# Two-layer graph aggregation, masked graph attention, hop and framelet convolutions

A Trainium2 kernel in raw Bass, and a series of changes to it. Each change is traced through the code, then its result is given.

The kernel streams a 4096 by 4096 adjacency matrix as transposed fp16 high and low tiles and multiplies it with feature chunks in six `product` passes, two of them before the attention layer and four after it. The attention layer runs over 32 blocks of 128 rows, with four heads per block and eight steps of 512 columns per head. In `phase` the tensor engine issues scores, weight transposes and value products, the scalar engine takes exponentials and copies, the vector engine masks scores and finishes each block; in a loop of its own the Pool engine stages rows and builds masks in two slots of `maskb`. Score tiles rotate over PSUM banks 0 and 1, turned weights over banks 2 to 5, and banks 6 and 7 serve the per-block side work. Hand-written semaphores order everything, with `Count.link` making the vector engine wait for its own instruction before the next dependent one.

## The inputs

The reference program's inputs, by name, type and shape:

~~~text
x: float32 [4096, 128]
adj: float32 [4096, 4096]
L0_gnn_W1: float32 [128, 128]
L0_gnn_b1: float32 [128]
L0_gnn_W2: float32 [128, 128]
L0_gnn_b2: float32 [128]
L1_gnn_Wq: float32 [128, 128]
L1_gnn_bq: float32 [128]
L1_gnn_Wk: float32 [128, 128]
L1_gnn_bk: float32 [128]
L1_gnn_Wv: float32 [128, 128]
L1_gnn_bv: float32 [128]
L1_gnn_Ws: float32 [128, 128]
L1_gnn_bs: float32 [128]
L1_gnn_Wb: float32 [384, 1]
L2_gnn_W: float32 [128, 128]
L2_gnn_b: float32 [128]
L3_gnn_d_list: float32 [3, 4096]
L3_gnn_weight: float32 [128, 128]
L3_gnn_filt: float32 [3, 4096]
L3_gnn_bias: float32 [128]
~~~

## The kernel

This version passes the check below. Parts that the changes do not touch are left out, as marked.

~~~python
from contextlib import ExitStack
import concourse.bass as bass
from concourse import mybir
from concourse.alu_op_type import AluOpType as ALU
ds = bass.ds
N, F, P = 4096, 128, 128
NB = N // P
CH = 512
BPC = CH // P
NCH = N // CH
TQ = 4
TC = NB // TQ
K_NEAR = 4
HEADS, C = 4, 32
JD = 3
LN_EPS = 1e-5
SPLIT = 64.0
MASKED = -1e30
ATT_SCALE = 1.0 / float(C) ** 0.5
GRP = 1024
NG = N // GRP
EXP = 1024
STEPS = NB // 4
DVE_STEPS = [1, 4, 6]
ACT_STEPS = [t for t in range(STEPS) if t not in DVE_STEPS]
S_RING = 2
T_RING = 4
LAG = 3
K_AGG1, K_AGG2, K_HOP1, K_HOP2, K_FRM1, K_FRM2 = range(6)
class Count:
    def __init__(self, eng, sem):
        self.eng, self.sem, self.base, self.turn, self.n = eng, sem, 0, None, 0
    def link(self, ins):
        self.n += 1
        ins.then_inc(self.sem, 1)
        self.eng.wait_ge(self.sem, self.value())
    def value(self):
        if self.turn is None:
            return self.base + self.n
        i, first, per_turn = self.turn
        return i * per_turn + (self.base + self.n - first * per_turn)
    def enter(self, i, first, per_turn):
        self.base, self.n, self.turn = self.base + self.n, 0, (i, first, per_turn)
    def leave(self, turns):
        _, _, per_turn = self.turn
        assert self.n == per_turn, (self.n, per_turn)
        self.base, self.n, self.turn = self.base + turns * per_turn, 0, None
def graph_layers_kernel(nc, x, adj, W1, b1, W2, b2, Wq, bq, Wk, bk, Wv, bv, Ws, bs, Wb, Wh, bh,
                        d_list, Wf, filt, bf, out):
    f32, bf16, f16, u32 = mybir.dt.float32, mybir.dt.bfloat16, mybir.dt.float16, mybir.dt.uint32
    ACT = mybir.ActivationFunctionType
    X_AX = mybir.AxisListType.X
    adjT = nc.dram_tensor("adjT_tiles", (NCH * TQ * P, 2 * TC * CH), f16).ap()
    gtab = nc.dram_tensor("scaled_x_rows", (N, F), f32).ap()
    ctx = ExitStack()
    with ctx:
        def sb(name, shape, dt=f32):
            return ctx.enter_context(nc.sbuf_tensor(name, shape, dt))
        def sem(name):
            return ctx.enter_context(nc.semaphore(name))
        RES = TQ - 1
        xres = sb("xres", [P, NB * F])
        XA = sb("XA", [P, NB * F])
# ... lines 64 to 113 left out
        e_c, e_q = e_cq[:, 0:CH], e_cq[:, CH:2 * CH]
        e_sum = sb("e_sum", [P, BPC])
        e_var = sb("e_var", [P, BPC])
        e_std = sb("e_std", [P, BPC])
        oc = sb("oc", [P, 2, CH])
        xst = sb("xst", [P, 2, F])
        xTst = sb("xTst", [P, 2, P])
        q_full = sb("q_full", [P, 2, P])
        q_hi = sb("q_hi", [P, 2, P], f16)
# ... lines 123 to 132 left out
        cat_t = oc[:, 0, 0:3 * F]
        gate_z = sb("gate_z", [P, 1])
        gate_e = sb("gate_e", [P, 1])
        gate_b = sb("gate_b", [P, 1])
        att = sb("att", [P, F])
        xr_new = oc[:, 1, 0:F]
        o_sum = oc[:, 1, F:2 * F]
        st6 = sb("st6", [P, 6])
        mv = sb("mv", [P, 2])
        a_std = sb("a_std", [P, 1])
        a_rstd = sb("a_rstd", [P, 1])
        PS = ctx.enter_context(nc.psum_tensor("PS", [P, 8 * CH], f32))
        def bank(b):
            return PS[:, b * CH:(b + 1) * CH]
        R2h = R2[:, :].bitcast(f16)
        zT = [R2h[:, 0:N], R2h[:, N:2 * N]]
        scaled_x = R2[:, N:2 * N]
        XA16 = XA[:, :].bitcast(f16)
        XB16 = maskb[:, :, :].rearrange("p s n -> p (s n)").bitcast(f16)
        op_A = [XA16[:, 0:N], XA16[:, N:2 * N]]
# ... lines 153 to 158 left out
        V = XA
        W_1, W_2, W_H, W_F, W_Q, W_K, W_V, W_S = (w_sb[:, i, :] for i in range(8))
        B_1, B_2, B_H, B_F, B_V, B_S = (bias_sb[:, i, :] for i in range(6))
        weight_of = [W_1, W_2, W_H, W_H, W_F, ident[:, :]]
        operand_of = [op_A, op_A, op_A, op_B, op_A, op_B]
        def by_block(ap):
            return ap.rearrange("p (b f) -> p b f", f=F)
        def over_blocks(vec):
            return vec.unsqueeze(1).to_broadcast([P, BPC, F])
        def over_features(vec, n=BPC, f=F):
            return vec.unsqueeze(2).to_broadcast([P, n, f])
        consts_in = sem("consts_in")
        made = sem("made")
# ... lines 172 to 216 left out
        v_taken = sem("v_taken")
        k_ready = sem("k_ready")
        k_halved = sem("k_halved")
        k_stacked = sem("k_stacked")
        mask_rows_in = sem("mask_rows_in")
        mask_ready = sem("mask_ready")
        xst_ready = sem("xst_ready")
        xT_turned = sem("xT_turned")
        xT_copied = sem("xT_copied")
        xr_taken = sem("xr_taken")
        q_ready = sem("q_ready")
        q_halved = sem("q_halved")
        q_stacked = sem("q_stacked")
        s_ready = sem("s_ready")
        s_taken = sem("s_taken")
        max_ready = sem("max_ready")
        exp_done = sem("exp_done")
        pt_ready = sem("pt_ready")
        pt_by_act = sem("pt_by_act")
        pt_by_dve = sem("pt_by_dve")
        o_ready = sem("o_ready")
        o_copied = sem("o_copied")
        o_turned = sem("o_turned")
        gate_in = sem("gate_in")
        gate_exp = sem("gate_exp")
        avar_ready = sem("avar_ready")
        astd_ready = sem("astd_ready")
        att_done = sem("att_done")
        passed = sem("passed")
        act_link = sem("act_link")
        dve_link = sem("dve_link")
        def loads_before(k, q):
            return NCH * k if k <= K_HOP1 or q >= RES else NCH * K_HOP1 + (NCH - 1) * (k - K_HOP1)
        def is_kept(k, q):
            return k >= K_HOP1 and q < RES
        N_CONSTS = 0
        consts = []
        consts.append((by_block(xres[:, :]), x.rearrange("(b p) f -> p b f", p=P)))
        for i, w in enumerate((W1, W2, Wh, Wf, Wq, Wk, Wv, Ws)):
            consts.append((w_sb[:, i, :], w))
# ... lines 257 to 264 left out
        N_CONSTS = 16 * len(consts)
        N_MADE = 14
        def apart(eng):
            eng.sem_inc(passed, 1)
        block = ctx.enter_context(nc.Block())
        @block.sync
        def _(sp):
# ... lines 272 to 274 left out
            def load_rows(j, q):
                src = adj[ds(j * CH, CH), q * TC * P:(q + 1) * TC * P]
                sp.dma_start(tiles[:, q % 2, :].rearrange("p (b m) -> p b m", b=BPC),
                             src.rearrange("(b p) m -> p b m", p=P)).then_inc(rows_in[q % 2], 16)
# ... lines 279 to 290 left out
            def load_tile(j, q):
                sp.dma_start(tiles16[:, q, :, :, :].rearrange("p a c n -> p (a c n)"),
                             adjT[ds((j * TQ + q) * P, P), :]).then_inc(tile_in[q], 16)
            def slot_free(k, j, q):
                if q < RES:
                    sp.wait_ge(tile_used[q], j + (loads_before(k, q) - (1 if is_kept(k, q) else 0)))
                else:
                    sp.wait_ge(y_ready, j + NCH * k)
            def load_rest(k):
                with sp.Fori(1, NCH) as j:
                    for q in range(TQ):
                        slot_free(k, j, q)
                        apart(sp)
                        load_tile(j, q)
# ... lines 305 to 322 left out
            def load_mask_rows(b):
                sp.dma_start(adj_rows[:, :], adj[ds(b * P, P), :]).then_inc(mask_rows_in, 16)
            sp.wait_ge(att_done, 1)
            load_mask_rows(0)
            with sp.Fori(1, NB) as b:
# ... lines 328 to 330 left out
            def keep_tile(q):
                sp.dma_start(kept[q].rearrange("p a c n -> p (a c n)"), adjT[q * P:(q + 1) * P, :])\
                    .then_inc(kept_in[q], 16)
# ... lines 334 to 346 left out
        def _(pool):
            pool.memset(ident[:, :], 0.0).then_inc(made, 1)
            pool.wait_ge(made, 1)
            pool.affine_select(out=ident[:, :], in_=ident[:, :], compare_op=ALU.not_equal, fill=1.0,
                               base=0, pattern=[[-1, P]], channel_multiplier=1).then_inc(made, 1)
            fills = [(eps_ln, LN_EPS), (zero1, 0.0), (neg_half, -0.5 * SPLIT ** 2), (ones3, 1.0)]
            fills += [(lo_q[C * r:C * (r + 1)], -1.0 if r >= 2 else 0.0) for r in range(4)]
            fills += [(lo_k[C * r:C * (r + 1)], -1.0 if r % 2 else 0.0) for r in range(4)]
            for n, (t, value) in enumerate(fills):
                pool.wait_ge(made, n + 2)
                pool.memset(t[:, :], value).then_inc(made, 1)
            pool.wait_ge(table_out, 16)
            def gather(b, s):
                pool.tensor_copy(idx_st[:, s, :], near_idx[:, ds(b * K_NEAR, K_NEAR)])\
                    .then_inc(idx_staged, 1)
                pool.wait_ge(idx_staged, b + 1)
                apart(pool)
                for n in range(K_NEAR):
                    pool.indirect_dma_start(
                        out=gat[:, s, n, :], out_offset=None, in_=gtab[:, :],
                        in_offset=bass.IndirectOffsetOnAxis(ap=idx_st[:, s, n:n + 1], axis=0),
                    ).then_inc(rows_gathered[s], 16)
            gather(0, 0)
            gather(1, 1)
            with pool.Fori(1, NB // 2) as i:
                for s in range(2):
                    b = i * 2 + s
                    pool.wait_ge(u_ready, b - 1)
                    pool.wait_ge(rows_gathered[s], i * (16 * K_NEAR))
                    gather(b, s)
            pool.wait_ge(k_stacked, NCH * HEADS)
            def stage_x(b, s):
                pool.tensor_copy(xst[:, s, :], xres[:, ds(b * F, F)]).then_inc(xst_ready, 1)
            def mask(b, s):
                pool.wait_ge(mask_rows_in, b * 16 + 16)
                apart(pool)
                pool.tensor_scalar(maskb[:, s, :], adj_rows[:, :], 0.0, MASKED, ALU.is_equal, ALU.mult)\
                    .then_inc(mask_ready, 1)
            for s in range(2):
                stage_x(s, s)
            mask(1, 1)
            with pool.Fori(1, NB // 2) as i:
                for s in range(2):
                    b = i * 2 + s
                    pool.wait_ge(xT_turned, b - 1)
                    stage_x(b, s)
                    pool.wait_ge(s_taken, (b - 1) * (HEADS * STEPS))
                    mask(b, s)
        @block.tensor
        def _(pe):
# ... lines 397 to 400 left out
            def turn_tile(j, q, first):
                pe.wait_ge(rows_in[q % 2], j * 32 + 16 * (q // 2 + 1))
                for c in range(TC):
                    if not first:
                        pe.wait_ge(bank_split, j * (TQ * TC) + ((q - 1) * TC + c + 1))
                    for b in range(BPC):
                        src = tiles[:, q % 2, (b * TC + c) * P:(b * TC + c + 1) * P]
                        ins = pe.transpose(PS[:, c * CH + b * P:c * CH + (b + 1) * P], src, ident[:, :])
                    ins.then_inc(bank_turned, 1)
            def turn_chunk(j, first):
                for q in range(TQ):
                    turn_tile(j, q, first and q == 0)
# ... lines 413 to 416 left out
            def product(k):
                X = operand_of[k]
# ... lines 419 to 442 left out
                def weigh(j, s, fresh=False):
                    if not fresh:
                        pe.wait_ge(e_taken, j + first_c)
                    pe.wait_ge(y_copied, j + (first_c + 1))
                    for b in range(BPC):
                        ins = pe.matmul(bank(2 + s)[:, b * P:(b + 1) * P], yT_sb[:, s, b * P:(b + 1) * P],
                                        weight_of[k], start=True, stop=True)
                    ins.then_inc(e_ready, 1)
                def turn_z(j, s):
                    pe.wait_ge(z_ready, j + 1)
                    for b in range(BPC):
                        ins = pe.transpose(bank(4 + s)[:, b * P:(b + 1) * P],
                                           zc[:, s, b * P:(b + 1) * P], ident[:, :])
                    ins.then_inc(zT_turned, 1)
                def sum_z(j, s):
                    pe.wait_ge(zT_ready, j + 1)
                    pe.matmul(PS[0:JD, 6 * CH:7 * CH], neg_half[:, :], sqz[:, s, :], start=True,
                              stop=True).then_inc(sq_ready, 1)
                def add_near(j, s):
                    pe.wait_ge(u_ready, j * BPC + BPC)
                    for b in range(BPC):
                        ins = pe.matmul(bank(s)[:, b * P:(b + 1) * P], near_u[:, s * BPC + b, :],
                                        ident[:, :], start=False, stop=(b == BPC - 1),
                                        skip_group_check=True)
                    ins.then_inc(y_ready, 1)
# ... lines 468 to 510 left out
            def kv_chunk(j, s, first):
# ... lines 512 to 517 left out
                if not first:
                    pe.wait_ge(v_taken, j - 1)
                for b in range(BPC):
                    ins = pe.matmul(bank(6 + s)[:, b * P:(b + 1) * P], yT_sb[:, s, b * P:(b + 1) * P],
                                    W_V, start=True, stop=True)
                ins.then_inc(v_ready, 1)
                for h in range(HEADS):
                    if not (first and s == 0):
                        pe.wait_ge(k_halved, j * HEADS + (h + 1 - HEADS))
                    pe.matmul(bank(h), wk4[:, h, :, :].rearrange("p r c -> p (r c)"), yT_sb[:, s, :],
                              start=True, stop=True).then_inc(k_ready, 1)
            pe.wait_ge(att_done, 1)
            kv_chunk(0, 0, True)
            kv_chunk(1, 1, True)
            with pe.Fori(1, NCH // 2) as i:
                kv_chunk(i * 2, 0, False)
                kv_chunk(i * 2 + 1, 1, False)
            pe.wait_ge(k_stacked, NCH * HEADS)
            pe.wait_ge(v_taken, NCH)
            def turn_x(b, s, m):
                pe.wait_ge(xst_ready, b + 1)
                pe.transpose(bank(m)[:, 0:P], xst[:, s, :], ident[:, :]).then_inc(xT_turned, 1)
            def queries(b, s, pr, m):
                if pr == 0:
                    pe.wait_ge(xT_copied, b + 1)
                    pe.matmul(bank(m)[:, 0:F], xTst[:, s, :], W_S, start=True, stop=True)
                else:
                    pe.wait_ge(q_halved, b * 2 + 1)
                for hh in range(2):
                    o = P + hh * P
                    ins = pe.matmul(bank(m)[:, o:o + P],
                                    wq4[:, 2 * pr + hh, :, :].rearrange("p r c -> p (r c)"),
                                    xTst[:, s, :], start=True, stop=True)
                ins.then_inc(q_ready, 1)
            def scores(v, qb, s, h, t, first):
                if t == 0 and h % 2 == 0:
                    pe.wait_ge(q_stacked, qb * 2 + (h // 2 + 1))
                if not (first and t < S_RING):
                    pe.wait_ge(s_taken, v * STEPS + (t - S_RING + 1))
                pe.matmul(bank(t % S_RING), qst[:, s, h, :], kst[:, h, t * CH:(t + 1) * CH],
                          start=True, stop=True).then_inc(s_ready, 1)
            def turn_weights(v, h, t):
                if t % (EXP // CH) == 0:
                    pe.wait_ge(exp_done, v * (N // EXP) + (t // (EXP // CH) + 1))
                for r in range(4):
                    col = (4 * t + r) * P
                    ins = pe.transpose(bank(S_RING + t % T_RING)[:, r * P:(r + 1) * P],
                                       att_w[h][:, col:col + P], ident[:, :])
                ins.then_inc(pt_ready, 1)
            def weigh_values(b, s, v, h, t, prev, prevprev):
                if t in ACT_STEPS:
                    pe.wait_ge(pt_by_act, v * len(ACT_STEPS) + (ACT_STEPS.index(t) + 1))
                else:
                    pe.wait_ge(pt_by_dve, v * len(DVE_STEPS) + (DVE_STEPS.index(t) + 1))
                if t == 0 and h == 0 and prev:
                    if prevprev:
                        pe.wait_ge(gate_in, b - 1)
# ... lines 575 to 585 left out
            def turn_out(b, m, asked):
                pe.wait_ge(o_copied, b + 1)
                if asked:
                    pe.wait_ge(q_halved, b * 2 + 6)
                for h in range(HEADS):
                    ins = pe.transpose(bank(m)[:, h * P:(h + 1) * P], oTs[:, h, :], ident[:, :])
                ins.then_inc(o_turned, 1)
            def phase(b, s, h, prev, prevprev, nxt):
                v = b * HEADS + h
                for t in range(STEPS):
                    if t >= LAG:
                        weigh_values(b, s, v, h, t - LAG, prev, prevprev)
                    elif h > 0:
                        weigh_values(b, s, v - 1, h - 1, STEPS + t - LAG, prev, prevprev)
                    elif prev:
                        weigh_values(b - 1, 1 - s, v - 1, HEADS - 1, STEPS + t - LAG, True, True)
                    turn_weights(v, h, t)
                    if h < 2 or nxt:
                        scores(v + 2, b if h < 2 else b + 1, s if h < 2 else 1 - s, (h + 2) % HEADS,
                               t, False)
                    if nxt and h == 0 and t == 5:
                        if prev:
                            pe.wait_ge(o_copied, b)
                        else:
                            pe.wait_ge(q_halved, 2)
                        turn_x(b + 1, 1 - s, 7 - s)
                    if nxt and h == 1 and t % 4 == 0:
                        queries(b + 1, 1 - s, t // 4, 7 - s)
                    if prev and h == 2 and t == 0:
                        turn_out(b - 1, 7 - s, nxt)
            turn_x(0, 0, 7)
            queries(0, 0, 0, 7)
            queries(0, 0, 1, 7)
            for v in range(2):
# ... lines 620 to 633 left out
            turn_out(NB - 1, 7, False)
            pe.wait_ge(att_done, NB + 1)
            for k in (K_HOP1, K_HOP2, K_FRM1, K_FRM2):
                product(k)
        @block.scalar
        def _(act):
            chain = Count(act, act_link)
            act.wait_ge(made, N_MADE)
            def store_tile(t, q):
                act.wait_ge(bank_split, t * TC + TC)
                act.dma_start(adjT[ds(t * P, P), :],
                              tiles16[:, 2 + q % 2, :, :, :].rearrange("p a c n -> p (a c n)"))\
                    .then_inc(adjT_out[q % 2], 16)
            def copy_tile(j, q, first, fresh):
                if not fresh:
                    act.wait_ge(adjT_out[q % 2], j * 32 + 16 * (q // 2))
                for c in range(TC):
                    act.wait_ge(bank_turned, j * (TQ * TC) + (q * TC + c + 1))
                    act.activation(tiles16[:, 2 + q % 2, 0, c, :], bank(c), ACT.Copy, scale=SPLIT)\
                        .then_inc(bank_copied, 1)
                    if c == TC // 2 and not first:
                        store_tile(j * TQ + (q - 1), q - 1)
# ... lines 656 to 661 left out
            act.wait_ge(deg_ready, 2)
            act.activation(deg[:, :], rowsum[:, :], ACT.Sqrt, bias=zero1[:, :]).then_inc(deg_root, 1)
            def product(k):
                first_c = NCH * k
                def chunk(j, s, n_ln, n_sw):
                    act.wait_ge(y_ready, j + (first_c + 1))
                    act.activation(yT_sb[:, s, :], bank(s), ACT.Copy, scale=1.0 / SPLIT ** 2)\
                        .then_inc(y_copied, 1)
                    if k == K_AGG1:
                        act.wait_ge(zT_turned, j + 1)
                        act.activation(zT[0][:, ds(j * CH, CH)], bank(4 + s), ACT.Copy, scale=SPLIT)\
                            .then_inc(act_link, 1)
                        act.activation(sqz[:, s, :], bank(4 + s), ACT.Square, bias=zero1[:, :])\
                            .then_inc(act_link, 1)
                        act.wait_ge(act_link, j * 2 + 2)
                        act.sem_inc(zT_ready, 1)
                    if k in (K_HOP1, K_HOP2):
                        act.wait_ge(swish_in, j + (n_sw + 1))
                        act.activation(e_exp[:, :], e_t[:, :], ACT.Exp, scale=-1.0, bias=zero1[:, :])\
                            .then_inc(swish_exp, 1)
                    if k in (K_AGG2, K_HOP2, K_FRM2):
                        act.wait_ge(var_ready, j + (n_ln + 1))
                        act.activation(e_std[:, :], e_var[:, :], ACT.Sqrt, scale=1.0 / F,
                                       bias=eps_ln[:, :]).then_inc(std_ready, 1)
                    if k == K_FRM2:
                        act.wait_ge(out_ready, j + 1)
                        act.dma_start(out[ds(j * CH, CH), :].rearrange("(b p) f -> p b f", p=P),
                                      by_block(oc[:, s, :])).then_inc(out_stored[s], 16)
                n_ln = {K_AGG2: 0, K_HOP2: NCH, K_FRM2: 2 * NCH}.get(k)
                n_sw = {K_HOP1: 0, K_HOP2: NCH}.get(k)
                with act.Fori(0, NCH // 2) as i:
                    for s in range(2):
                        chunk(i * 2 + s, s, n_ln, n_sw)
            product(K_AGG1)
            def keys(b, s, first):
                if not first:
                    act.wait_ge(near_found, b - 1)
                for g in range(NG):
                    act.wait_ge(keys_ready, b * NG + (g + 1))
                    act.activation(key_rows[s][:, g * GRP:(g + 1) * GRP], PS[:, g * GRP:(g + 1) * GRP],
                                   ACT.Copy).then_inc(keys_copied, 1)
# ... lines 703 to 709 left out
            act.wait_ge(d_near, 1)
            act.activation(near_t[:, :], near_s[:, :], ACT.Sqrt, bias=zero1[:, :]).then_inc(s_near, 1)
            act.wait_ge(s_near, 1)
            act.activation(near_s[:, :], near_t[:, :], ACT.Exp, scale=-0.5, bias=zero1[:, :])\
                .then_inc(s_near, 1)
            act.wait_ge(deg2_ready, 1)
            act.activation(deg[:, :], rdeg2[:, :], ACT.Sqrt, bias=zero1[:, :]).then_inc(deg2_root, 1)
            act.wait_ge(x_ready[K_AGG2], NCH)
            act.dma_start(gtab.rearrange("(b p) f -> p b f", p=P), by_block(scaled_x))\
                .then_inc(table_out, 16)
            product(K_AGG2)
            def kv_chunk(j, s, first):
# ... lines 722 to 725 left out
                for h in range(HEADS):
                    r = h % 2
                    act.wait_ge(k_ready, j * HEADS + (h + 1))
                    if not (first and s == 0 and h < 2):
                        act.wait_ge(k_stacked, j * HEADS + (h - 1))
                    act.activation(pts[r], bank(h), ACT.Identity, bias=bk4[:, h:h + 1],
                                   scale=SPLIT)\
                        .then_inc(act_link, 1)
                    act.activation(khi[:, r, :], bank(h), ACT.Identity, bias=bk4[:, h:h + 1],
                                   scale=SPLIT)\
                        .then_inc(k_halved, 1)
            khi = maskb[:, 0, 0:2 * CH].bitcast(f16).rearrange("p (r n) -> p r n", r=2)
            kv_chunk(0, 0, True)
            kv_chunk(1, 1, True)
            with act.Fori(1, NCH // 2) as i:
                kv_chunk(i * 2, 0, False)
                kv_chunk(i * 2 + 1, 1, False)
            def copy_xT(b, s, m):
                act.wait_ge(xT_turned, b + 1)
                act.activation(xTst[:, s, :], bank(m)[:, 0:P], ACT.Copy).then_inc(xT_copied, 1)
            def halve_queries(b, s, pr, m, first):
                act.wait_ge(q_ready, b * 2 + (pr + 1))
                if pr == 0:
                    act.wait_ge(xr_taken, b + 1)
                if not (first and pr == 0):
                    act.wait_ge(q_stacked, b * 2 + pr)
                for hh in range(2):
                    h = 2 * pr + hh
                    src = bank(m)[:, P + hh * P:P + (hh + 1) * P]
                    act.activation(q_full[:, hh, :], src, ACT.Identity, bias=bq4[:, h:h + 1],
                                   scale=SPLIT)\
                        .then_inc(act_link, 1)
                    ins = act.activation(q_hi[:, hh, :], src, ACT.Identity, bias=bq4[:, h:h + 1],
                                   scale=SPLIT)
                ins.then_inc(q_halved, 1)
            def exponentials(v, s, h, i):
                if i == 0:
                    act.wait_ge(max_ready, v + 1)
                w = att_w[h][:, i * EXP:(i + 1) * EXP]
                act.activation(w, w, ACT.Exp, bias=nbias[:, h:h + 1], scale=ATT_SCALE / SPLIT ** 2,
                               accum_out=den[:, s, h, i:i + 1]).then_inc(exp_done, 1)
            def copy_turned(v, t):
                act.wait_ge(pt_ready, v * STEPS + (t + 1))
                act.activation(pts[t % T_RING], bank(S_RING + t % T_RING), ACT.Copy).then_inc(pt_by_act, 1)
            def copy_out(b, m):
                act.wait_ge(o_ready, b + 1)
                act.activation(oTs[:, :, :].rearrange("p r n -> p (r n)"), bank(m), ACT.Copy)\
                    .then_inc(o_copied, 1)
            def gate(b):
                act.wait_ge(gate_in, b + 1)
                act.activation(gate_e[:, :], gate_z[:, :], ACT.Exp, scale=-1.0, bias=zero1[:, :])\
                    .then_inc(gate_exp, 1)
            def root(b):
                act.wait_ge(avar_ready, b + 1)
                act.activation(a_std[:, :], mv[:, 1:2], ACT.Sqrt, bias=eps_ln[:, :]).then_inc(astd_ready, 1)
            def phase(b, s, h, prev, nxt):
                v = b * HEADS + h
                for t in range(STEPS):
                    if prev and h == 0 and t == LAG:
                        copy_out(b - 1, 7 - s)
                    if t in ACT_STEPS:
                        copy_turned(v, t)
                    if nxt and h == 0 and t == 6:
                        copy_xT(b + 1, 1 - s, 7 - s)
                    if nxt and h == 1 and t % 4 == 2:
                        halve_queries(b + 1, 1 - s, t // 4, 7 - s, False)
                    if prev and h == 3 and t == 0:
                        gate(b - 1)
                    if prev and h == 3 and t == 6:
                        root(b - 1)
                    if t % 2 == 1 and (h < HEADS - 1 or nxt):
                        exponentials(v + 1, s if h < HEADS - 1 else 1 - s, (h + 1) % HEADS, t // 2)
            copy_xT(0, 0, 7)
            halve_queries(0, 0, 0, 7, True)
            halve_queries(0, 0, 1, 7, True)
            for i in range(N // EXP):
                exponentials(0, 0, 0, i)
            for s in range(2):
                for h in range(HEADS):
                    phase(s, s, h, s > 0, True)
            with act.Fori(1, NB // 2 - 1) as i:
                for s in range(2):
                    for h in range(HEADS):
                        phase(i * 2 + s, s, h, True, True)
            for s in range(2):
                for h in range(HEADS):
                    phase(NB - 2 + s, s, h, True, s == 0)
            copy_out(NB - 1, 7)
            gate(NB - 1)
            root(NB - 1)
            for k in (K_HOP1, K_HOP2, K_FRM1, K_FRM2):
                product(k)
        @block.vector
        def _(dve):
            chain = Count(dve, dve_link)
            link = chain.link
            dve.wait_ge(consts_in, N_CONSTS)
            dve.wait_ge(made, N_MADE)
            link(dve.tensor_tensor(frm_t[:, :, :], frm[:, 0, :, :], frm[:, 1, :, :], ALU.mult))
# ... lines 825 to 827 left out
            for h in range(HEADS):
                for w4, w in ((wq4, W_Q), (wk4, W_K)):
                    link(dve.tensor_copy(w4[:, h, :, :], w[:, C * h:C * (h + 1)].unsqueeze(1)
                                         .to_broadcast([P, 4, C])))
            link(dve.tensor_scalar(bq4[:, :], bq4[:, :], SPLIT, None, ALU.mult))
# ... lines 833 to 835 left out
            def split_tile(j, q):
                for c in range(TC):
                    dve.wait_ge(bank_copied, j * (TQ * TC) + (q * TC + c + 1))
                    dve.scalar_tensor_tensor(tiles16[:, 2 + q % 2, 1, c, :], bank(c), SPLIT,
                                             tiles16[:, 2 + q % 2, 0, c, :], ALU.mult, ALU.subtract)\
                        .then_inc(bank_split, 1)
            def sum_rows(j, q):
                dve.wait_ge(rows_in[q % 2], j * 32 + 16 * (q // 2 + 1))
                dve.tensor_reduce(rs_part[:, q, ds(j * BPC, BPC)],
                                  tiles[:, q % 2, :].rearrange("p (b m) -> p b m", b=BPC),
                                  X_AX, ALU.add).then_inc(rows_summed, 1)
# ... lines 847 to 855 left out
            def split(k, j, src):
                hi, lo = (part[:, ds(j * CH, CH)] for part in operand_of[k])
                link(dve.tensor_scalar(hi, src, SPLIT, None, ALU.mult))
                dve.scalar_tensor_tensor(lo, src, SPLIT, hi, ALU.mult, ALU.subtract).then_inc(x_ready[k], 1)
                dve.wait_ge(x_ready[k], j + 1)
            def scale_x(k, r):
                for j in range(NCH):
                    g = scaled_x[:, j * CH:(j + 1) * CH]
                    link(dve.tensor_tensor(by_block(g), by_block(xres[:, j * CH:(j + 1) * CH]),
                                           over_features(r[:, j * BPC:(j + 1) * BPC]), ALU.mult))
                    split(k, j, g)
# ... lines 867 to 984 left out
            def search(b, s):
                dve.wait_ge(keys_copied, b * NG + NG)
                apart(dve)
                link(dve.max(top8[:, s, :], key_rows[s]))
                apart(dve)
                dve.max_index(idx8[:, s, :], top8[:, s, :], key_rows[s]).then_inc(near_found, 1)
                dve.tensor_copy(near_key[:, ds(b * K_NEAR, K_NEAR)], top8[:, s, 0:K_NEAR])
                dve.wait_ge(near_found, b + 1)
                link(dve.tensor_copy(near_idx[:, ds(b * K_NEAR, K_NEAR)], idx8[:, s, 0:K_NEAR]))
# ... lines 994 to 1011 left out
            def stage_chunk(j, s):
                dve.tensor_copy(oc[:, s, :], xres[:, ds(j * CH, CH)]).then_inc(kx_staged, 1)
            def kv_chunk(j, s, nxt):
                if nxt:
# ... lines 1016 to 1020 left out
                for h in range(HEADS):
                    dve.wait_ge(k_halved, j * HEADS + (h + 1))
                    dve.scalar_tensor_tensor(kst[:, h, ds(j * CH, CH)], khi[:, h % 2, :], lo_k[:, :],
                                             pts[h % 2], ALU.mult, ALU.add).then_inc(k_stacked, 1)
            stage_chunk(0, 0)
# ... lines 1026 to 1032 left out
            def take_scores(v, s, h, t):
                dve.wait_ge(s_ready, v * STEPS + (t + 1))
                apart(dve)
                dve.tensor_tensor_reduce(
                    out=att_w[h][:, t * CH:(t + 1) * CH], in0=bank(t % S_RING),
                    in1=maskb[:, s, t * CH:(t + 1) * CH], scale=1.0, scalar=-3.0e38, op0=ALU.add,
                    op1=ALU.max, accum_out=mx_part[:, t:t + 1]).then_inc(s_taken, 1)
                if t == STEPS - 1:
                    dve.wait_ge(s_taken, v * STEPS + (t + 1))
                    link(dve.tensor_reduce(mx4[:, s, h:h + 1], mx_part[:, :], X_AX, ALU.max))
                    dve.tensor_scalar(nbias[:, h:h + 1], mx4[:, s, h:h + 1], -ATT_SCALE / SPLIT ** 2, None,
                                      ALU.mult).then_inc(max_ready, 1)
            def stack_queries(b, s, pr):
                dve.wait_ge(q_halved, b * 2 + (pr + 1))
                dve.scalar_tensor_tensor(qst[:, s, 2 * pr:2 * pr + 2, :], q_hi[:, :, :], lo_q[:, :],
                                         q_full[:, :, :], ALU.mult, ALU.add).then_inc(q_stacked, 1)
            def take_xr(b, m):
                dve.wait_ge(q_ready, b * 2 + 1)
                dve.tensor_tensor(xr_new[:, :], bank(m)[:, 0:F], B_S, ALU.add).then_inc(xr_taken, 1)
            def keep_xr(b, s):
                dve.wait_ge(xr_taken, b + 1)
                link(dve.tensor_copy(cat[:, s, F:2 * F], xr_new[:, :]))
            def copy_turned(v, t):
                dve.wait_ge(pt_ready, v * STEPS + (t + 1))
                dve.tensor_copy(pts[t % T_RING], bank(S_RING + t % T_RING)).then_inc(pt_by_dve, 1)
            def weigh_heads(b, s, part):
                if part == 0:
                    dve.wait_ge(exp_done, b * (HEADS * N // EXP) + (HEADS * N // EXP))
                    link(dve.tensor_reduce(den4[:, :], den[:, s, :, :], X_AX, ALU.add))
                elif part == 1:
                    link(dve.reciprocal(rden4[:, :], den4[:, :]))
                else:
                    link(dve.scalar_tensor_tensor(rden4[:, :], mx4[:, s, :], MASKED / 10, rden4[:, :],
                                                  ALU.is_gt, ALU.mult))
            def normalise(b, s, m, part):
                if part == 0:
                    dve.wait_ge(o_turned, b + 1)
                    link(dve.tensor_reduce(o_sum[:, :].rearrange("p (h c) -> p h c", h=HEADS),
                                           bank(m).rearrange("p (h r c) -> p h c r", h=HEADS, r=4),
                                           X_AX, ALU.add))
                elif part == 1:
                    link(dve.tensor_tensor(cat[:, s, 0:F].rearrange("p (c h) -> p h c", h=HEADS),
                                           o_sum[:, :].rearrange("p (h c) -> p h c", h=HEADS),
                                           over_features(rden4[:, :], HEADS, C), ALU.mult))
                elif part == 2:
                    link(dve.tensor_tensor(cat[:, s, 2 * F:3 * F], cat[:, s, 0:F], cat[:, s, F:2 * F],
                                           ALU.subtract))
                else:
                    link(dve.tensor_tensor_reduce(out=cat_t[:, :], in0=cat[:, s, :], in1=wb_sb[:, :],
                                                  scale=1.0, scalar=0.0, op0=ALU.mult, op1=ALU.add,
                                                  accum_out=gate_z[:, :]))
                    dve.sem_inc(gate_in, 1)
            def blend(b, s, part):
                if part == 0:
                    dve.wait_ge(gate_exp, b + 1)
                    link(dve.tensor_scalar(gate_b[:, :], gate_e[:, :], -1.0, -1.0, ALU.mult, ALU.add))
                elif part == 1:
                    link(dve.reciprocal(gate_b[:, :], gate_b[:, :]))
                elif part == 2:
                    link(dve.scalar_tensor_tensor(att[:, :], cat[:, s, 2 * F:3 * F], gate_b[:, :],
                                                  cat[:, s, 0:F], ALU.mult, ALU.add))
                elif part == 3:
                    link(dve.tensor_tensor(att[:, :], att[:, :], xres[:, ds(b * F, F)], ALU.add))
                elif part == 4:
                    link(dve.bn_stats(st6[:, :], att[:, :]))
                else:
                    apart(dve)
                    link(dve.bn_aggr(mv[:, :], st6[:, :]))
                    dve.sem_inc(avar_ready, 1)
            def finish(b, part):
                if part == 0:
                    dve.wait_ge(astd_ready, b + 1)
                    link(dve.reciprocal(a_rstd[:, :], a_std[:, :]))
                else:
                    dve.tensor_scalar(xres[:, ds(b * F, F)], att[:, :], mv[:, 0:1], a_rstd[:, :],
                                      ALU.subtract, ALU.mult).then_inc(att_done, 1)
            def phase(b, s, h, prev, nxt):
                v = b * HEADS + h
                for t in range(STEPS):
                    if t in DVE_STEPS:
                        copy_turned(v, t)
                    if h < 2 or nxt:
                        if h == 2 and t == 0:
                            dve.wait_ge(mask_ready, b + 2)
                        take_scores(v + 2, s if h < 2 else 1 - s, (h + 2) % HEADS, t)
                    if h == 0 and prev and t < 3:
                        weigh_heads(b - 1, 1 - s, t)
                    if h == 1 and nxt:
                        if t == 1:
                            take_xr(b + 1, 7 - s)
                        if t in (4, 7):
                            stack_queries(b + 1, 1 - s, t // 5)
                    if h == 2 and prev and 2 <= t < 6:
                        normalise(b - 1, 1 - s, 7 - s, t - 2)
                    if h == 3 and prev:
                        if 1 <= t < 7:
                            blend(b - 1, 1 - s, t - 1)
                    if h == 3 and nxt and t == 6:
                        keep_xr(b + 1, 1 - s)
                    if h == 3 and prev and t == 7:
                        finish(b - 1, 0)
                        finish(b - 1, 1)
            dve.wait_ge(mask_rows_in, 16)
            dve.tensor_scalar(maskb[:, 0, :], adj_rows[:, :], 0.0, MASKED, ALU.is_equal, ALU.mult)\
                .then_inc(mask_ready, 1)
            take_xr(0, 7)
            stack_queries(0, 0, 0)
            stack_queries(0, 0, 1)
            keep_xr(0, 0)
            dve.wait_ge(mask_ready, 1)
            for v in range(2):
                for t in range(STEPS):
                    take_scores(v, 0, v, t)
            for s in range(2):
                for h in range(HEADS):
                    phase(s, s, h, s > 0, True)
            with dve.Fori(1, NB // 2 - 1) as i:
                chain.enter(i, 1, 2 * (4 + 3 + 4 + 6 + 1 + 1))
                for s in range(2):
                    for h in range(HEADS):
                        phase(i * 2 + s, s, h, True, True)
            chain.leave(NB // 2 - 2)
            for s in range(2):
                for h in range(HEADS):
                    phase(NB - 2 + s, s, h, True, s == 0)
            for part in range(3):
                weigh_heads(NB - 1, 1, part)
            for part in range(4):
                normalise(NB - 1, 1, 7, part)
            for part in range(6):
                blend(NB - 1, 1, part)
            for part in range(2):
                finish(NB - 1, part)
            dve.wait_ge(att_done, NB + 1)
            for j in range(NCH):
                split(K_HOP1, j, xres[:, j * CH:(j + 1) * CH])
            for k in (K_HOP1, K_HOP2, K_FRM1, K_FRM2):
                product(k)
_INS = ['x', 'adj', 'L0_gnn_W1', 'L0_gnn_b1', 'L0_gnn_W2', 'L0_gnn_b2', 'L1_gnn_Wq', 'L1_gnn_bq',
        'L1_gnn_Wk', 'L1_gnn_bk', 'L1_gnn_Wv', 'L1_gnn_bv', 'L1_gnn_Ws', 'L1_gnn_bs', 'L1_gnn_Wb',
        'L2_gnn_W', 'L2_gnn_b', 'L3_gnn_d_list', 'L3_gnn_weight', 'L3_gnn_filt', 'L3_gnn_bias']
_OUTS = [((4096, 128), 'float32')]
def kernel(**inputs):
    import numpy as _np
    import concourse.bacc as _bacc
# ... lines 1178 to 1181 left out
    for name in _INS:
        a = _np.ascontiguousarray(inputs[name])
        arrays[f"in_{name}_dram"] = a
        args.append(nc.dram_tensor(f"in_{name}_dram", a.shape, _mybir.dt.from_np(a.dtype), kind="ExternalInput").ap())
    for i, (shape, dtype) in enumerate(_OUTS):
        dt = _mybir.dt.from_np(_np.dtype(dtype))
        args.append(nc.dram_tensor(f"out_{i}_dram", shape, dt, kind="ExternalOutput").ap())
# ... lines 1189 to 1193 left out
~~~

## The check

Each version is built for the chip and then run in the instruction-level simulator with its race detector on. The run must end, and the outputs must be finite and agree with the reference within bounds. A version can fail by a data race (a PSUM bank conflict among them), a semaphore race, a deadlock, NaN or inf, wrong values, a read of memory that it has not written, or a refusal by the build. The simulator fills memory that was never written with NaN and refuses most reads of bytes that still belong to an earlier tile.

## Change 1, to the kernel above

~~~diff
--- before.py
+++ after.py
@@ -223,6 +223,7 @@
         xst_ready = sem("xst_ready")
         xT_turned = sem("xT_turned")
         xT_copied = sem("xT_copied")
+        xr_ready = sem("xr_ready")
         xr_taken = sem("xr_taken")
         q_ready = sem("q_ready")
         q_halved = sem("q_halved")
@@ -540,8 +541,10 @@
             def queries(b, s, pr, m):
                 if pr == 0:
                     pe.wait_ge(xT_copied, b + 1)
-                    pe.matmul(bank(m)[:, 0:F], xTst[:, s, :], W_S, start=True, stop=True)
+                    pe.matmul(bank(m)[:, 0:F], xTst[:, s, :], W_S, start=True,
+                              stop=True).then_inc(xr_ready, 1)
                 else:
+                    pe.wait_ge(xr_taken, b + 1)
                     pe.wait_ge(q_halved, b * 2 + 1)
                 for hh in range(2):
                     o = P + hh * P
@@ -607,6 +610,7 @@
                         if prev:
                             pe.wait_ge(o_copied, b)
                         else:
+                            pe.wait_ge(xr_taken, 1)
                             pe.wait_ge(q_halved, 2)
                         turn_x(b + 1, 1 - s, 7 - s)
                     if nxt and h == 1 and t % 4 == 0:
@@ -745,8 +749,6 @@
                 act.activation(xTst[:, s, :], bank(m)[:, 0:P], ACT.Copy).then_inc(xT_copied, 1)
             def halve_queries(b, s, pr, m, first):
                 act.wait_ge(q_ready, b * 2 + (pr + 1))
-                if pr == 0:
-                    act.wait_ge(xr_taken, b + 1)
                 if not (first and pr == 0):
                     act.wait_ge(q_stacked, b * 2 + pr)
                 for hh in range(2):
@@ -1047,7 +1049,7 @@
                 dve.scalar_tensor_tensor(qst[:, s, 2 * pr:2 * pr + 2, :], q_hi[:, :, :], lo_q[:, :],
                                          q_full[:, :, :], ALU.mult, ALU.add).then_inc(q_stacked, 1)
             def take_xr(b, m):
-                dve.wait_ge(q_ready, b * 2 + 1)
+                dve.wait_ge(xr_ready, b + 1)
                 dve.tensor_tensor(xr_new[:, :], bank(m)[:, 0:F], B_S, ALU.add).then_inc(xr_taken, 1)
             def keep_xr(b, s):
                 dve.wait_ge(xr_taken, b + 1)
@@ -1135,8 +1137,8 @@
             dve.wait_ge(mask_rows_in, 16)
             dve.tensor_scalar(maskb[:, 0, :], adj_rows[:, :], 0.0, MASKED, ALU.is_equal, ALU.mult)\
                 .then_inc(mask_ready, 1)
+            stack_queries(0, 0, 0)
             take_xr(0, 7)
-            stack_queries(0, 0, 0)
             stack_queries(0, 0, 1)
             keep_xr(0, 0)
             dve.wait_ge(mask_ready, 1)
~~~

The change has the W_S matmul signal a new semaphore xr_ready that take_xr waits on, moves the xr_taken wait from halve_queries to the tensor engine, and puts stack_queries(0, 0, 0) ahead of the first take_xr. Two things are to be checked: whether take_xr's read of bank(m) stays apart from the other engines' accesses to that bank, and whether the reordered startup waits can all be met.

`take_xr` reads columns 0 to 127 of `bank(m)` on the vector engine; `halve_queries` reads columns 128 to 383 on the scalar engine. For block 1 both use bank 7, inside `phase(0, 0, 1, ...)`. At t = 1 `take_scores` first waits for `s_ready` at 26, from a matmul behind both query matmuls, so `take_xr(1, 7)` is clear of the tensor engine. At t = 2 `halve_queries(1, 1, 0, 7, False)` waits for `q_ready` at 3 and for `q_stacked` at 2, a value reached at startup. Apart from `keep_xr` on the vector engine itself, `xr_taken` is awaited only by the tensor engine, ahead of later writes. Nothing orders the two reads. The PSUM page of the Trainium skill counts two reads of one bank and quadrant as a collision, disjoint columns included.

At startup `stack_queries(0, 0, 0)` needs `q_halved` at 1, which the scalar engine gives after `q_ready` alone. `take_xr(0, 7)` then releases `queries(0, 0, 1, 7)`. Every wait is met and block 0 is ordered, so the run reaches block 1 and races there.

Verdict: it fails with a data race.

Result: the version failed with a data race.

~~~text
PsumBankConflict: PSUM bank conflict (core 0): Activation READ(PS) and the earlier DVE READ(PS) both use PSUM bank 7, partitions 0-31, and nothing orders them: the earlier instruction is DVE instruction #915 and engine Activation is only synchronized with DVE instructions through #909. Two engines may not access one 2048-byte PSUM bank within the same 32-partition quadrant at the same time, reads included and whether or not their bytes overlap (here partitions 0-127 on DVE and 0-127 on Activation): the bank is one single-ported RAM per partition and the hardware does not arbitrate. On trn2 the NEFF runs to completion and NRT reports TRAINIUM_NC_ERROR_TYPE_PSUM_COLLISION (NRT_EXEC_COMPLETED_WITH_ERR, code 1004), a colliding read can return corrupted data and a colliding Activation or DVE write is mostly dropped; measured for every pairing of a PE write, an Activation read or write and a DVE read or write in one block, clean across quadrants and across banks. Order the two with a semaphore wait, or put them on different banks. (neuron-cc's scheduler fences such pairs, in a pass concourse does not run; Tile serializes the accesses to each PSUM bank.)
[cut]
~~~

## Change 2, to the kernel above

~~~diff
--- before.py
+++ after.py
@@ -223,6 +223,7 @@
         xst_ready = sem("xst_ready")
         xT_turned = sem("xT_turned")
         xT_copied = sem("xT_copied")
+        xr_ready = sem("xr_ready")
         xr_taken = sem("xr_taken")
         q_ready = sem("q_ready")
         q_halved = sem("q_halved")
@@ -379,7 +380,6 @@
                 pool.tensor_copy(xst[:, s, :], xres[:, ds(b * F, F)]).then_inc(xst_ready, 1)
             def mask(b, s):
                 pool.wait_ge(mask_rows_in, b * 16 + 16)
-                apart(pool)
                 pool.tensor_scalar(maskb[:, s, :], adj_rows[:, :], 0.0, MASKED, ALU.is_equal, ALU.mult)\
                     .then_inc(mask_ready, 1)
             for s in range(2):
@@ -540,8 +540,10 @@
             def queries(b, s, pr, m):
                 if pr == 0:
                     pe.wait_ge(xT_copied, b + 1)
-                    pe.matmul(bank(m)[:, 0:F], xTst[:, s, :], W_S, start=True, stop=True)
+                    pe.matmul(bank(m)[:, 0:F], xTst[:, s, :], W_S, start=True,
+                              stop=True).then_inc(xr_ready, 1)
                 else:
+                    pe.wait_ge(xr_taken, b + 1)
                     pe.wait_ge(q_halved, b * 2 + 1)
                 for hh in range(2):
                     o = P + hh * P
@@ -607,6 +609,7 @@
                         if prev:
                             pe.wait_ge(o_copied, b)
                         else:
+                            pe.wait_ge(xr_taken, 1)
                             pe.wait_ge(q_halved, 2)
                         turn_x(b + 1, 1 - s, 7 - s)
                     if nxt and h == 1 and t % 4 == 0:
@@ -745,8 +748,6 @@
                 act.activation(xTst[:, s, :], bank(m)[:, 0:P], ACT.Copy).then_inc(xT_copied, 1)
             def halve_queries(b, s, pr, m, first):
                 act.wait_ge(q_ready, b * 2 + (pr + 1))
-                if pr == 0:
-                    act.wait_ge(xr_taken, b + 1)
                 if not (first and pr == 0):
                     act.wait_ge(q_stacked, b * 2 + pr)
                 for hh in range(2):
~~~

The change drops apart(pool) from mask, adds an xr_ready increment to the W_S matmul, and replaces the xr_taken wait in halve_queries with tensor-engine waits on xr_taken. Two things are to be checked: whether the mask_rows_in wait still holds back the tensor_scalar that writes maskb, and whether the reads of bank(m) by take_xr and halve_queries are kept apart as that bank requires.

`pool.wait_ge(mask_rows_in, b * 16 + 16)` still stands directly ahead of the `tensor_scalar`. Each `load_mask_rows` adds 16, so the value names b + 1 loads. The dropped call only added one to `passed`. The write of `maskb` is held back by the same wait.

At startup `queries(0, 0, 0, 7)` writes bank 7: W_S into columns 0 to 127, the queries into columns 128 to 383, and its last matmul raises `q_ready` to 1. That one value releases two engines. On the vector engine `take_xr(0, 7)` waits for `q_ready` at 1 and reads columns 0 to 127. On the scalar engine `halve_queries(0, 0, 0, 7, True)` waits for `q_ready` at 1, skips the `q_stacked` wait because `first and pr == 0`, and reads columns 128 to 383.

The new `pe.wait_ge(xr_taken, b + 1)` holds the tensor engine's next writes, not these reads. Both cover all 128 partitions of one bank with nothing between them. Disjoint columns do not separate them, so they race.

Verdict: it fails with a data race.

Result: the version failed with a data race.

~~~text
PsumBankConflict: PSUM bank conflict (core 0): Activation READ(PS) and the earlier DVE READ(PS) both use PSUM bank 7, partitions 0-31, and nothing orders them: the earlier instruction is DVE instruction #849 and engine Activation is only synchronized with DVE instructions through #847. Two engines may not access one 2048-byte PSUM bank within the same 32-partition quadrant at the same time, reads included and whether or not their bytes overlap (here partitions 0-127 on DVE and 0-127 on Activation): the bank is one single-ported RAM per partition and the hardware does not arbitrate. On trn2 the NEFF runs to completion and NRT reports TRAINIUM_NC_ERROR_TYPE_PSUM_COLLISION (NRT_EXEC_COMPLETED_WITH_ERR, code 1004), a colliding read can return corrupted data and a colliding Activation or DVE write is mostly dropped; measured for every pairing of a PE write, an Activation read or write and a DVE read or write in one block, clean across quadrants and across banks. Order the two with a semaphore wait, or put them on different banks. (neuron-cc's scheduler fences such pairs, in a pass concourse does not run; Tile serializes the accesses to each PSUM bank.)
[cut]
~~~

## Change 3, to the kernel above

This one passes the check and is taken as given; a later change starts from it.

~~~diff
--- before.py
+++ after.py
@@ -223,6 +223,7 @@
         xst_ready = sem("xst_ready")
         xT_turned = sem("xT_turned")
         xT_copied = sem("xT_copied")
+        xr_ready = sem("xr_ready")
         xr_taken = sem("xr_taken")
         q_ready = sem("q_ready")
         q_halved = sem("q_halved")
@@ -540,7 +541,8 @@
             def queries(b, s, pr, m):
                 if pr == 0:
                     pe.wait_ge(xT_copied, b + 1)
-                    pe.matmul(bank(m)[:, 0:F], xTst[:, s, :], W_S, start=True, stop=True)
+                    pe.matmul(bank(m)[:, 0:F], xTst[:, s, :], W_S, start=True,
+                              stop=True).then_inc(xr_ready, 1)
                 else:
                     pe.wait_ge(q_halved, b * 2 + 1)
                 for hh in range(2):
~~~

## Change 4, on top of change 3

~~~diff
--- before.py
+++ after.py
@@ -1049,7 +1049,7 @@
                 dve.scalar_tensor_tensor(qst[:, s, 2 * pr:2 * pr + 2, :], q_hi[:, :, :], lo_q[:, :],
                                          q_full[:, :, :], ALU.mult, ALU.add).then_inc(q_stacked, 1)
             def take_xr(b, m):
-                dve.wait_ge(q_ready, b * 2 + 1)
+                dve.wait_ge(xr_ready, b + 1)
                 dve.tensor_tensor(xr_new[:, :], bank(m)[:, 0:F], B_S, ALU.add).then_inc(xr_taken, 1)
             def keep_xr(b, s):
                 dve.wait_ge(xr_taken, b + 1)
~~~

The change makes take_xr wait for xr_ready, which the W_S matmul increments, in place of q_ready, which the last query matmul of the pair increments. Two things are to be checked: whether take_xr's read of bank(m) is kept apart from the two query matmuls that follow into the same bank, and whether the count b + 1 on xr_ready names the W_S matmul of block b.

In `queries(0, 0, 0, 7)` the W_S matmul writes columns 0 to 127 of bank 7 and raises `xr_ready` to 1. Two query matmuls follow in the tensor engine's stream with no wait between, writing columns 128 to 255 and 256 to 383 of bank 7; only the second raises `q_ready`. At startup the vector engine fills `maskb[:, 0, :]` and goes to `take_xr(0, 7)`, whose one tie to the tensor engine is now `xr_ready` at 1. Its read of bank 7 is therefore unordered against both query matmuls. A bank is one RAM per partition, so a matmul write and a vector read collide there even in disjoint columns. The `xr_taken` wait in `halve_queries` holds only the scalar engine.

The pr = 0 branch runs once per block, so `b + 1` does name the W_S matmul of block b, and the bytes read are finished ones. In `phase`, `take_scores` at t = 1 waits for `s_ready` from a matmul behind the query matmuls. Block 0 has no such wait, and the race is met there.

Verdict: it fails with a data race.

Result: the version failed with a data race.

~~~text
PsumBankConflict: PSUM bank conflict (core 0): DVE READ(PS) and the earlier PE WRITE(PS) both use PSUM bank 7, partitions 0-31, and nothing orders them: the earlier instruction is PE instruction #3821 and engine DVE is only synchronized with PE instructions through #3819. Two engines may not access one 2048-byte PSUM bank within the same 32-partition quadrant at the same time, reads included and whether or not their bytes overlap (here partitions 0-127 on PE and 0-127 on DVE): the bank is one single-ported RAM per partition and the hardware does not arbitrate. On trn2 the NEFF runs to completion and NRT reports TRAINIUM_NC_ERROR_TYPE_PSUM_COLLISION (NRT_EXEC_COMPLETED_WITH_ERR, code 1004), a colliding read can return corrupted data and a colliding Activation or DVE write is mostly dropped; measured for every pairing of a PE write, an Activation read or write and a DVE read or write in one block, clean across quadrants and across banks. Order the two with a semaphore wait, or put them on different banks. (neuron-cc's scheduler fences such pairs, in a pass concourse does not run; Tile serializes the accesses to each PSUM bank.)
[cut]
~~~

## Change 5, to the kernel above

~~~diff
--- before.py
+++ after.py
@@ -139,8 +139,9 @@
         o_sum = oc[:, 1, F:2 * F]
         st6 = sb("st6", [P, 6])
         mv = sb("mv", [P, 2])
-        a_std = sb("a_std", [P, 1])
-        a_rstd = sb("a_rstd", [P, 1])
+        mv_all = sb("mv_all", [P, NB, 2])
+        a_std = sb("a_std", [P, NB])
+        a_rstd = sb("a_rstd", [P, NB])
         PS = ctx.enter_context(nc.psum_tensor("PS", [P, 8 * CH], f32))
         def bank(b):
             return PS[:, b * CH:(b + 1) * CH]
@@ -242,6 +243,7 @@
         avar_ready = sem("avar_ready")
         astd_ready = sem("astd_ready")
         att_done = sem("att_done")
+        att_kept = sem("att_kept")
         passed = sem("passed")
         act_link = sem("act_link")
         dve_link = sem("dve_link")
@@ -791,8 +793,6 @@
                         halve_queries(b + 1, 1 - s, t // 4, 7 - s, False)
                     if prev and h == 3 and t == 0:
                         gate(b - 1)
-                    if prev and h == 3 and t == 6:
-                        root(b - 1)
                     if t % 2 == 1 and (h < HEADS - 1 or nxt):
                         exponentials(v + 1, s if h < HEADS - 1 else 1 - s, (h + 1) % HEADS, t // 2)
             copy_xT(0, 0, 7)
@@ -812,7 +812,8 @@
                     phase(NB - 2 + s, s, h, True, s == 0)
             copy_out(NB - 1, 7)
             gate(NB - 1)
-            root(NB - 1)
+            act.wait_ge(avar_ready, NB)
+            act.activation(a_std[:, :], mv_all[:, :, 1], ACT.Sqrt, bias=eps_ln[:, :]).then_inc(astd_ready, 1)
             for k in (K_HOP1, K_HOP2, K_FRM1, K_FRM2):
                 product(k)
         @block.vector
@@ -1095,16 +1096,20 @@
                     link(dve.tensor_tensor(att[:, :], att[:, :], xres[:, ds(b * F, F)], ALU.add))
                 elif part == 4:
                     link(dve.bn_stats(st6[:, :], att[:, :]))
-                else:
+                elif part == 5:
+                    dve.tensor_copy(xres[:, ds(b * F, F)], att[:, :]).then_inc(att_kept, 1)
                     apart(dve)
                     link(dve.bn_aggr(mv[:, :], st6[:, :]))
-                    dve.sem_inc(avar_ready, 1)
-            def finish(b, part):
-                if part == 0:
-                    dve.wait_ge(astd_ready, b + 1)
-                    link(dve.reciprocal(a_rstd[:, :], a_std[:, :]))
                 else:
-                    dve.tensor_scalar(xres[:, ds(b * F, F)], att[:, :], mv[:, 0:1], a_rstd[:, :],
+                    dve.wait_ge(att_kept, b + 1)
+                    dve.tensor_copy(mv_all[:, ds(b, 1), :], mv[:, :].unsqueeze(1)).then_inc(avar_ready, 1)
+            def finish():
+                dve.wait_ge(avar_ready, NB)
+                dve.wait_ge(astd_ready, 1)
+                link(dve.reciprocal(a_rstd[:, :], a_std[:, :]))
+                for b in range(NB):
+                    dve.tensor_scalar(xres[:, b * F:(b + 1) * F], xres[:, b * F:(b + 1) * F],
+                                      mv_all[:, b, 0:1], a_rstd[:, b:b + 1],
                                       ALU.subtract, ALU.mult).then_inc(att_done, 1)
             def phase(b, s, h, prev, nxt):
                 v = b * HEADS + h
@@ -1125,13 +1130,10 @@
                     if h == 2 and prev and 2 <= t < 6:
                         normalise(b - 1, 1 - s, 7 - s, t - 2)
                     if h == 3 and prev:
-                        if 1 <= t < 7:
+                        if 1 <= t:
                             blend(b - 1, 1 - s, t - 1)
                     if h == 3 and nxt and t == 6:
                         keep_xr(b + 1, 1 - s)
-                    if h == 3 and prev and t == 7:
-                        finish(b - 1, 0)
-                        finish(b - 1, 1)
             dve.wait_ge(mask_rows_in, 16)
             dve.tensor_scalar(maskb[:, 0, :], adj_rows[:, :], 0.0, MASKED, ALU.is_equal, ALU.mult)\
                 .then_inc(mask_ready, 1)
@@ -1147,7 +1149,7 @@
                 for h in range(HEADS):
                     phase(s, s, h, s > 0, True)
             with dve.Fori(1, NB // 2 - 1) as i:
-                chain.enter(i, 1, 2 * (4 + 3 + 4 + 6 + 1 + 1))
+                chain.enter(i, 1, 2 * (4 + 3 + 4 + 6 + 1))
                 for s in range(2):
                     for h in range(HEADS):
                         phase(i * 2 + s, s, h, True, True)
@@ -1159,12 +1161,11 @@
                 weigh_heads(NB - 1, 1, part)
             for part in range(4):
                 normalise(NB - 1, 1, 7, part)
-            for part in range(6):
+            for part in range(7):
                 blend(NB - 1, 1, part)
-            for part in range(2):
-                finish(NB - 1, part)
-            dve.wait_ge(att_done, NB + 1)
+            finish()
             for j in range(NCH):
+                dve.wait_ge(att_done, (j + 1) * BPC + 1)
                 split(K_HOP1, j, xres[:, j * CH:(j + 1) * CH])
             for k in (K_HOP1, K_HOP2, K_FRM1, K_FRM2):
                 product(k)
~~~

The change stores each block's unnormalised att in xres and its statistics in mv_all, then takes one square root and normalises all blocks after the attention loop. Two things are to be checked: whether att, mv, mv_all and xres are each written and read in order until finish uses them, and whether the links made in one Fori turn equal the per_turn passed to chain.enter.

`att` is final after part 3, a linked add. Part 5 copies it into block b of `xres` and raises `att_kept`; part 6 waits for `att_kept` at `b + 1`, so the copy is done before the next block rewrites `att`. `bn_aggr` into `mv` is linked before part 6 copies `mv` to its own row of `mv_all`. The next `bn_aggr` lies behind many linked instructions on VectorE's queue, strict FIFO in the Trainium skill's TensorE page, so that copy has read `mv`. Blocks 0 to 30 come from phases and block 31 from the tail: `avar_ready` reaches 32 without needing `astd_ready`. The scalar engine then takes one root; `finish` waits for both, links the reciprocal and normalises 32 blocks. `att_done` goes from 1 to 33, and chunk j waits for `(j + 1) * BPC + 1`, its last block.

The four phases of one block link 4 times in `take_scores`, 3 in `weigh_heads`, 4 in `normalise`, 6 in `blend` (part 6 has none) and 1 in `keep_xr`: 18. Two blocks make 36, the value passed to `chain.enter`, so every link waits for its own count.

Verdict: it passes the check.

Result: the version passed the check.

## Change 6, to the kernel above

~~~diff
--- before.py
+++ after.py
@@ -223,6 +223,7 @@
         xst_ready = sem("xst_ready")
         xT_turned = sem("xT_turned")
         xT_copied = sem("xT_copied")
+        xr_ready = sem("xr_ready")
         xr_taken = sem("xr_taken")
         q_ready = sem("q_ready")
         q_halved = sem("q_halved")
@@ -745,8 +746,6 @@
                 act.activation(xTst[:, s, :], bank(m)[:, 0:P], ACT.Copy).then_inc(xT_copied, 1)
             def halve_queries(b, s, pr, m, first):
                 act.wait_ge(q_ready, b * 2 + (pr + 1))
-                if pr == 0:
-                    act.wait_ge(xr_taken, b + 1)
                 if not (first and pr == 0):
                     act.wait_ge(q_stacked, b * 2 + pr)
                 for hh in range(2):
@@ -1135,8 +1134,8 @@
             dve.wait_ge(mask_rows_in, 16)
             dve.tensor_scalar(maskb[:, 0, :], adj_rows[:, :], 0.0, MASKED, ALU.is_equal, ALU.mult)\
                 .then_inc(mask_ready, 1)
+            stack_queries(0, 0, 0)
             take_xr(0, 7)
-            stack_queries(0, 0, 0)
             stack_queries(0, 0, 1)
             keep_xr(0, 0)
             dve.wait_ge(mask_ready, 1)
~~~

The change declares xr_ready without using it, removes the xr_taken wait from halve_queries, and issues stack_queries(0, 0, 0) before the first take_xr. Two things are to be checked: whether halve_queries and take_xr are still kept from accessing bank(m) together, and whether the second queries call for a block writes bank(m) only after take_xr has finished reading it.

For block 0 `stack_queries(0, 0, 0)` waits for `q_halved` at 1, raised by the last activation of `halve_queries(0, 0, 0, 7, True)`. `take_xr(0, 7)` stands behind it on the vector queue, so it reads bank 7 after that call's scalar reads. For block 1 `halve_queries(1, 1, 0, 7, False)` waits for `q_ready` at 3 and `q_stacked` at 2, and neither needs `take_xr(1, 7)`. Those two reads of bank 7 are unordered, a fault that lies inside `phase(0, 0, 1, ...)`.

An earlier one is met at startup. `queries(0, 0, 1, 7)` waits only for `q_halved` at 1 and then writes columns 128 to 383 of bank 7. The same increment releases `stack_queries(0, 0, 0)`, and right behind it `take_xr(0, 7)` reads columns 0 to 127. `take_xr` raises `xr_taken`, but with the wait gone from `halve_queries` that count no longer stands behind `q_halved`. The matmul write and the vector read follow one event with nothing between them, in one bank on all 128 partitions. They race before any phase runs.

Verdict: it fails with a data race.

Result: the version failed with a data race.

~~~text
PsumBankConflict: PSUM bank conflict (core 0): PE WRITE(PS) and the earlier DVE READ(PS) both use PSUM bank 7, partitions 0-31, and nothing orders them: the earlier instruction is DVE instruction #850 and engine PE is only synchronized with DVE instructions through #847. Two engines may not access one 2048-byte PSUM bank within the same 32-partition quadrant at the same time, reads included and whether or not their bytes overlap (here partitions 0-127 on DVE and 0-127 on PE): the bank is one single-ported RAM per partition and the hardware does not arbitrate. On trn2 the NEFF runs to completion and NRT reports TRAINIUM_NC_ERROR_TYPE_PSUM_COLLISION (NRT_EXEC_COMPLETED_WITH_ERR, code 1004), a colliding read can return corrupted data and a colliding Activation or DVE write is mostly dropped; measured for every pairing of a PE write, an Activation read or write and a DVE read or write in one block, clean across quadrants and across banks. Order the two with a semaphore wait, or put them on different banks. (neuron-cc's scheduler fences such pairs, in a pass concourse does not run; Tile serializes the accesses to each PSUM bank.)
[cut]
~~~
